# A change to a kernel

A Trainium2 kernel in raw Bass. Each change is traced through the code before it is run; then its result is given, and at the end why.

## The inputs

From the reference program:

~~~python
kernel_name = 'mk_recurrent_d1_jaxref_r8_442af5'
~~~

The reference program's inputs, by name, type and shape:

~~~text
L0_attn_x: float32 [2, 1024, 512]
L0_attn_Wq: float32 [512, 512]
L0_attn_Wkv: float32 [512, 256]
L0_attn_Wo: float32 [512, 512]
L0_attn_bo: float32 [512]
L0_ffn_gate_w: float32 [1376, 512]
L0_ffn_up_w: float32 [1376, 512]
L0_ffn_down_w: float32 [512, 1376]
L0_ffn_gate_a: float32 [16, 512]
L0_ffn_gate_b: float32 [1376, 16]
L0_ffn_up_a: float32 [16, 512]
L0_ffn_up_b: float32 [1376, 16]
L0_ffn_down_a: float32 [16, 1376]
L0_ffn_down_b: float32 [512, 16]
~~~

## The kernel

This version passes the check below. Parts that the changes do not touch are left out, as marked.

~~~python
from contextlib import ExitStack
import concourse.bass as bass
from concourse import mybir
F32 = mybir.dt.float32
F32R = mybir.dt.float32r
BF16 = mybir.dt.bfloat16
ACT = mybir.ActivationFunctionType
ALU = mybir.AluOpType
AX = mybir.AxisListType
P = 128
C = 512
LOWEST = -3.0e38
DMA = 16
B, T, D, F, R = 2, 1024, 512, 1376, 16
H, G = 32, 8
HD, REP = D // H, H // G
TOK = B * T
KT = D // P
NCH, TT = TOK // C, C // P
NT = TOK // P
# ... lines 21 to 23 left out
NBLK = H * HD // P + 1
N = B * G
# ... lines 26 to 34 left out
NJ = len(JOBS)
# ... lines 36 to 40 left out
SLOTS = NJ * REP
# ... lines 42 to 49 left out
COPY_O = [15, 3]
STORE_O = [16, 4]
# ... lines 52 to 68 stand in the diff
        yield "fold", 0, i
    for h in range(NH):
        for c in range(NCH):
# ... lines 72 to 76 left out
    yield "b_turn", 6, 0
    for h in range(NH):
        yield "down_fold", h, 0
    for t in range(NT):
# ... lines 81 to 94 stand in the diff
    while done < LEAD:
# ... lines 96 to 102 stand in the diff
            due = LEAD + EARLY + MIDDLE + slot + 1 - SLOTS * (N + 1)
        while done < due:
            done += next(background)
    for _ in background:
# ... lines 107 to 113 left out
def matmul_hi_lo(pe, out, lhs_hi, lhs_lo, rhs_hi, rhs_lo, start, stop):
    pe.matmul(out, lhs_hi, rhs_hi, start=start, stop=False)
    pe.matmul(out, lhs_hi, rhs_lo, start=False, stop=False)
    return pe.matmul(out, lhs_lo, rhs_hi, start=False, stop=stop)
def layer(nc, x, Wq, Wkv, Wo, bo, gate_w, up_w, down_w, gate_a, gate_b, up_a, up_b, down_a, down_b, out):
# ... lines 119 to 123 left out
    with ExitStack() as ctx:
        def sbuf(stack, name, shape, dt=F32):
            return stack.enter_context(nc.sbuf_tensor(name, shape, dt))
        def low_in_place(stack, name, shape):
            with ExitStack() as brief:
                whole = sbuf(brief, name, shape)
            return whole, sbuf(stack, name + "_lo", shape, F32R)
        def sem(name):
            return ctx.enter_context(nc.semaphore(name))
# ... lines 133 to 145 left out
        sums = sbuf(ctx, "sums", [P, 2, C // 32])
        inv = sbuf(ctx, "inv", [P, 2, C // 32])
        ring = sbuf(ctx, "ring", [P, 8, D])
        a_low = sbuf(ctx, "a_low", [R, F])
        b_low = sbuf(ctx, "b_low", [P, 2, NH, R])
        with ExitStack() as first:
# ... lines 152 to 158 stand in the diff
                wkh = sbuf(own, "wk_hi", [P, KT, G, HD], F32R)
                wkl = sbuf(own, "wk_lo", [P, KT, G, HD], F32R)
                ph = sbuf(own, "proj_hi", [P, 2, C], F32R)
                pl = sbuf(own, "proj_lo", [P, 2, C], F32R)
                vs = sbuf(own, "v_sb", [P, G, TT, HD])
# ... lines 164 to 173 left out
        x_in = ring[:, :, :].rearrange("p (a t) d -> p a t d", a=2)
        a_gu = a_low[:, 0:2 * D].rearrange("r (i d) -> r i d", i=2)
        b_d = b_low[:, 0, 0:KT]
        with ExitStack() as second:
            dh = sbuf(second, "down_hi", [P, NH, D], F32R)
            dl = sbuf(second, "down_lo", [P, NH, D], F32R)
            woh = sbuf(second, "wo_hi", [P, KT, D], F32R)
            wo, wol = low_in_place(second, "wo", [P, KT, D])
            bias = sbuf(second, "bias", [P, D])
            yt = sbuf(second, "y_tanh", [P, D])
# ... lines 184 to 194 stand in the diff
        st = [psum(f"st{i}") for i in range(3)]
        ob = psum("o")
        bank = [psum(f"bank{i}") for i in range(2)]
        id_made = sem("id_made")
        mask_made = sem("mask_made")
        zero_made = sem("zero_made")
        const = sem("const")
# ... lines 202 to 211 stand in the diff
        xT_hi = sem("xT_hi")
        xT_lo = sem("xT_lo")
        p_hi = sem("p_hi")
        p_lo = sem("p_lo")
        p_stored = [sem(f"p_stored{i}") for i in range(2)]
        v_copied = sem("v_copied")
        v_stored = sem("v_stored")
# ... lines 219 to 233 left out
        hin_landed = [sem(f"hin_landed{i}") for i in range(2)]
        hh_done = sem("hh_done")
# ... lines 236 to 242 stand in the diff
        r1_done = sem("r1_done")
        r2_done = sem("r2_done")
        r3_done = sem("r3_done")
# ... lines 246 to 262 left out
        inv_done = sem("inv_done")
        r_stored = [sem(f"r_stored{i}") for i in range(2)]
        x_rows = x.rearrange("b t d -> (b t) d").rearrange("(c t p) d -> c p t d", p=P, t=TT)
        x_tiles = x.rearrange("b t d -> (b t) d").rearrange("(n p) d -> n p d", p=P)
# ... lines 267 to 270 left out
        low_rank = ((gate_w, gate_a, gate_b), (up_w, up_a, up_b))
        def bank_of(key):
# ... lines 273 to 280 stand in the diff
        def head_rows(h, n):
            return slice(64 * (h % 2), 64 * (h % 2) + n)
# ... lines 283 to 288 left out
        def _(pool):
# ... lines 290 to 294 left out
            pool.memset(mask[:, :], 0.0).then_inc(mask_made, 1)
            pool.wait_ge(mask_made, 1)
            pool.affine_select(out=mask[:, C - P:C], in_=mask[:, C - P:C], compare_op=ALU.is_ge, fill=LOWEST, base=0,
                               pattern=[[-1, P]], channel_multiplier=1).then_inc(mask_made, 1)
            pool.memset(o_sb[0:2, :, :], 1.0).then_inc(const, 1)
            pool.memset(k[:, :, :, :].bitcast(F32), 0.0).then_inc(const, 1)
            pool.memset(q[:, :, :, :].bitcast(F32), 0.0).then_inc(const, 1)
            pool.memset(v[:, :, :, :, :], 1.0).then_inc(const, 1)
            pool.memset(part[:, :, :, :], LOWEST).then_inc(const, 1)
            pool.memset(neg_pad[:, :], 0.0).then_inc(const, 1)
            def attention():
                for i, n in rounds():
                    j, h = divmod(n, REP)
                    if 0 <= i < N and h == REP - 1 and DIAGONAL[j]:
                        job = NJ * i + j
                        pool.wait_ge(exp_done, REP * (job + 1))
                        for col in DIAGONAL[j]:
                            blk = prob[:, job % 3, :, col:col + P]
                            ins = pool.affine_select(out=blk, in_=blk, compare_op=ALU.is_ge, fill=0.0, base=0,
                                                     pattern=[[0, REP], [1, P]], channel_multiplier=-1)
                        ins.then_inc(masked, 1)
                    yield
# ... lines 317 to 331 stand in the diff
        @block.sync
        def _(sp):
            def load_x(c):
                if c >= 2:
# ... lines 336 to 347 stand in the diff
                else:
                    dst = s["k"][:, b, :, :, t0:t0 + C]
                    parts = (hi, lo, hi)
                for j, part_ in enumerate(parts):
                    sp.dma_start(dst[:, j], part_).then_inc(p_stored[n % 2], DMA)
            def store_value(c):
                b, t0 = divmod(c * C, T)
                sp.wait_ge(v_copied, c + 1)
                sp.dma_start(s["v"][:, b].rearrange("g p t e -> p g t e")[:, :, t0 // P:t0 // P + TT],
                             vs[:, :, :, :]).then_inc(v_stored, DMA)
            def load_raw(n):
                if n == 0:
                    wait_filled(sp, ("turn", NCH - 1, KT - 1))
                if 8 <= n < 2 * NH + 8:
                    wait_filled(sp, ("fold", *divmod(n - 8, 2)))
                elif n >= 8:
                    wait_filled(sp, ("down_fold", n - 8 - 2 * NH, 0))
                if n < 2 * NH:
                    h, i = divmod(n, 2)
                    sp.dma_start(ring[0:rows[h], n % 8], low_rank[i][0][h * P:h * P + rows[h]])\
                        .then_inc(raw_landed[n % 8], DMA)
                else:
                    h = n - 2 * NH
                    sp.dma_start(ring[:, n % 8].rearrange("p (k h) -> p k h", k=KT)[:, :, 0:rows[h]],
                                 down_w.rearrange("(k p) h -> p k h", p=P)[:, :, h * P:h * P + rows[h]])\
                        .then_inc(raw_landed[n % 8], DMA)
# ... lines 374 to 381 left out
            def load_hidden(t):
                if t >= 2:
                    wait_filled(sp, ("down", t - 2, 0))
                else:
                    for i in range(3):
                        sp.wait_ge(hid_stored[i], DMA * len(range(i, NH * NCH, 3)))
                sp.dma_start(hin[:, t % 2, 0:FULL], s["hid"][0:FULL, :, t * P:(t + 1) * P].rearrange("h p n -> p h n"))\
                    .then_inc(hin_landed[t % 2], DMA)
                sp.dma_start(hin[0:rows[-1], t % 2, FULL], s["hid"][FULL, 0:rows[-1], t * P:(t + 1) * P])\
# ... lines 391 to 399 stand in the diff
                    for i in range(2):
                        sp.wait_ge(o_stored[i], DMA * (b + 1) * G)
                        sp.wait_ge(r_stored[i], DMA * (b + 1) * G)
# ... lines 403 to 413 stand in the diff
            def background():
# ... lines 415 to 432 stand in the diff
                    yield STEPS["fold"]
                    load_more_raw(i)
                for h in range(NH):
                    for c in range(NCH):
# ... lines 437 to 447 left out
                wait_filled(sp, ("up", NH - 1, NCH - 1))
                sp.dma_start(wo[:, :, :], Wo.rearrange("(k p) n -> p k n", p=P)).then_inc(wo_landed, DMA)
                sp.dma_start(bias[:, :], bo.rearrange("(o n) -> o n", o=1).to_broadcast((P, D))).then_inc(wo_landed, DMA)
                yield STEPS["b_turn"]
                for h in range(NH):
                    yield STEPS["down_fold"]
                    load_more_raw(2 * NH + h)
                    if h == 1:
# ... lines 456 to 486 stand in the diff
                        for h in range(REP):
# ... lines 488 to 502 left out
                    for a in range(2):
                        g = i - a
                        if 0 <= g < N:
                            if n == STORE_O[a]:
                                sp.wait_ge(o_copied, 2 * g + a + 1)
                                sp.dma_start(s["o"][g // G, a, g % G], o_sb[:, a]).then_inc(o_stored[a], DMA)
# ... lines 509 to 513 left out
                            if n == STORE_INV[a]:
                                sp.wait_ge(inv_done, 2 * g + a + 1)
                                sp.dma_start(s["r"][g // G, a, REP * (g % G):REP * (g % G + 1)]
# ... lines 517 to 532 stand in the diff
                    sp.dma_start(k[r0:r0 + 2, a, h].bitcast(F32).rearrange("r (a n) -> r a n", a=2), o_sb[0:2, :, :])\
                        .then_inc(ones_put, DMA)
            for i, (_, a_, b_) in enumerate(low_rank):
# ... lines 536 to 540 left out
            for i in range(8):
                sp.wait_ge(out_stored[i], DMA * NT // 8)
        @block.tensor
        def _(pe):
# ... lines 545 to 549 left out
            def turn_x(c, kt):
                pe.wait_ge(xn_ready, c + 1)
                out_ = take_bank(("turn", c, kt))
                for t in range(TT):
                    mm = pe.transpose(out_[:, t * P:(t + 1) * P], x_in[:, c % 2, t, kt * P:(kt + 1) * P], ident[:, :])
                mm.then_inc(filled, 1)
# ... lines 556 to 565 stand in the diff
                    mm = matmul_hi_lo(pe, out_[:, :], lh, ll, xh[:, c, kt], xl[:, c, kt], kt == 0, kt == KT - 1)
                    if kt == KT - 1:
                        mm.then_inc(filled, 1)
                    yield 1
            def value(c):
# ... lines 571 to 577 stand in the diff
                    yield 1
            def turn_b(n):
                out_ = take_bank(("b_turn", n, 0))
                if n == 0:
                    pe.wait_ge(low_landed, 6 * DMA)
                if n < 6:
                    i, piece = divmod(n, 3)
                    for h in range(4 * piece, min(NH, 4 * piece + 4)):
                        hp = rows[h]
                        c0 = (h - 4 * piece) * P
                        mm = pe.transpose(out_[0:R, c0:c0 + hp], b_low[0:hp, i, h], ident[0:hp, 0:hp])
                else:
                    pe.wait_ge(low_d_landed, 2 * DMA)
                    for kt in range(KT):
                        mm = pe.transpose(out_[0:R, kt * P:(kt + 1) * P], b_low[:, 0, kt], ident[:, :])
                mm.then_inc(filled, 1)
                yield STEPS["b_turn"]
            def fold(h, i):
# ... lines 596 to 599 left out
                out_ = take_bank(("fold", h, i))
# ... lines 601 to 604 left out
                for kt in range(KT):
                    mm = pe.matmul(out_[:, kt * P:kt * P + hp], a_gu[:, i, kt * P:(kt + 1) * P],
# ... lines 607 to 609 left out
            def hidden(h, c, i):
# ... lines 611 to 614 left out
                out_ = take_bank(key)
                for kt in range(KT):
                    mm = matmul_hi_lo(pe, out_[0:hp, :], wh[:, h % 2, i, kt, 0:hp], wl[:, h % 2, i, kt, 0:hp],
# ... lines 618 to 621 left out
            def fold_down(h):
# ... lines 623 to 626 left out
                out_ = take_bank(("down_fold", h, 0))
# ... lines 628 to 635 left out
            def down(t):
                pe.wait_ge(d_lo, NH)
                pe.wait_ge(hl_done, t + 1)
                out_ = take_bank(("down", t, 0))
                for h in range(NH):
                    hp = rows[h]
                    mm = matmul_hi_lo(pe, out_[:, :], hh[0:hp, t % 2, h], hl[0:hp, t % 2, h], dh[0:hp, h], dl[0:hp, h],
                                      h == 0, h == NH - 1)
                    if h == NH - 1:
                        mm.then_inc(filled, 1)
                    yield 1
            def output(t):
                pe.wait_ge(wo_lo, 1)
# ... lines 649 to 655 stand in the diff
                    yield 1
            def background():
                pe.wait_ge(id_made, 2)
# ... lines 659 to 670 stand in the diff
                    yield from fold(0, i)
                for h in range(NH):
                    for c in range(NCH):
                        for i in range(2):
                            yield from hidden(h, c, i)
                        if c == 1 and h + 1 < NH:
                            for i in range(2):
                                yield from fold(h + 1, i)
                yield from turn_b(6)
                for h in range(NH):
                    yield from fold_down(h)
                for t in range(NT):
# ... lines 683 to 689 stand in the diff
                if w == 0:
# ... lines 691 to 701 left out
            def scores_t(i, n):
# ... lines 703 to 708 left out
                for kt, q0, q1, col in JOBS[j]:
                    mm = pe.matmul(st[at % 3][:, col:col + q1 - q0], k[:, i % 2, h % 2, kt * P:(kt + 1) * P],
                                   q[:, i % 2, h // 2, q0:q1], start=True, stop=True)
                mm.then_inc(st_done, 1)
            def context(job):
# ... lines 714 to 722 left out
                for kt, q0, q1, col in JOBS[j]:
                    for h in range(REP):
                        mm = pe.matmul(ob[32 * h:32 * h + 2 * HD, q0 % C:q0 % C + q1 - q0],
# ... lines 726 to 749 left out
        def _(act):
            def root(c):
                act.wait_ge(ln, 8 * c + 3)
                nc.scalar.activation(small[:, 1], small[:, 0], ACT.Sqrt).then_inc(std_ready, 1)
# ... lines 754 to 764 stand in the diff
                nc.scalar.activation(ph[:, n % 2], bank_of(key)[:, :], ACT.Copy).then_inc(p_hi, 1)
            def copy_value(c):
                key = ("value", c, 0)
                wait_filled(act, key)
                if c:
                    act.wait_ge(v_stored, DMA * c)
                nc.scalar.activation(vs[:, :, :, :].rearrange("p g t e -> p t g e"),
                                     bank_of(key)[:, :].rearrange("p (t g e) -> p t g e", t=TT, g=G),
                                     ACT.Copy).then_inc(v_copied, 1)
            def copy_b(n):
# ... lines 775 to 781 left out
                nc.scalar.activation(dst, bank_of(key)[0:R, 0:wd], ACT.Copy).then_inc(bT_copied, 1)
            def split_weight(h, i):
# ... lines 784 to 786 left out
                if h == 0 and i == 0:
                    act.wait_ge(p_lo, NBLK * NCH)
# ... lines 789 to 791 left out
            def tanh(h, c):
# ... lines 793 to 796 left out
                if n == 0:
                    for i in range(2):
                        act.wait_ge(p_stored[i], 3 * DMA * NBLK * NCH // 2)
                    act.wait_ge(v_stored, DMA * NCH)
                else:
                    act.wait_ge(gated_done, n)
                nc.scalar.activation(th[0:hp], bank_of(key)[0:hp, :], ACT.Tanh, scale=0.5).then_inc(th_done, 1)
            def split_down(h):
                key = ("down_fold", h, 0)
                wait_filled(act, key)
                nc.scalar.activation(dh[0:rows[h], h], bank_of(key)[0:rows[h], :], ACT.Copy).then_inc(d_hi, 1)
            def split_wo():
                act.wait_ge(wo_landed, 2 * DMA)
                nc.scalar.activation(woh[:, :, :], wo[:, :, :], ACT.Copy).then_inc(wo_hi, 1)
            def split_hidden(t):
                act.wait_ge(hin_landed[t % 2], 2 * DMA * (t // 2 + 1))
                if t >= 2:
                    wait_filled(act, ("down", t - 2, 0))
# ... lines 815 to 817 left out
            def tanh_y(t):
                key = ("down", t, 0)
                wait_filled(act, key)
                if t:
                    act.wait_ge(y_done, t)
# ... lines 823 to 852 stand in the diff
                for i in range(2):
                    yield STEPS["fold"]
                    split_weight(0, i)
                for h in range(NH):
                    for c in range(NCH):
# ... lines 858 to 872 left out
                        split_hidden(0)
# ... lines 874 to 891 stand in the diff
                job, at = NJ * i + j, SLOTS * i + n
# ... lines 893 to 895 left out
                nc.scalar.activation(prob[:, job % 3, h, 0:JOB_COLS[j]], st[at % 3][:, 0:JOB_COLS[j]], ACT.Exp,
                                     scale=float(HD) ** -0.5).then_inc(exp_done, 1)
            def copy_max(g):
# ... lines 899 to 901 left out
                nc.scalar.activation(neg_rows[:, :], sb_[0][0:REP * 2 * QT, 0:P], ACT.Copy).then_inc(m_copied, 1)
            def copy_context(g, a):
# ... lines 904 to 909 left out
                nc.scalar.activation(o_sb[:, a], ob[:, :], ACT.Copy).then_inc(o_copied, 1)
# ... lines 911 to 922 left out
        def _(dve):
            def layernorm(c):
                base, sl = 8 * c, c % 2
# ... lines 926 to 933 stand in the diff
                    ins = dve.bn_aggr(mv[:, t], stats[:, t])
                step(1, ins)
                ve, std, y, a, r = (small[:, n] for n in range(5))
                step(2, dve.tensor_scalar(ve, mv[:, :, 1], 1e-5, None, ALU.add))
                dve.wait_ge(std_ready, c + 1)
                step(3, dve.reciprocal(y, std))
                step(4, dve.tensor_tensor(a, y, y, ALU.mult))
                step(5, dve.tensor_tensor(r, a, ve, ALU.mult))
                step(6, dve.tensor_scalar(a, r, -0.5, 1.5, ALU.mult, ALU.add))
                step(7, dve.tensor_tensor(r, y, a, ALU.mult))
                for t in range(TT):
                    ins = dve.tensor_scalar(x_in[:, sl, t], x_in[:, sl, t], mv[:, t, 0:1], r[:, t:t + 1],
                                            ALU.subtract, ALU.mult)
# ... lines 947 to 956 stand in the diff
                key = ("fold", h, i)
                hp = rows[h]
                dve.wait_ge(w_hi, 2 * h + i + 1)
                dve.tensor_tensor(wl[:, h % 2, i, :, 0:hp],
                                  bank_of(key)[:, :].rearrange("p (k h) -> p k h", k=KT)[:, :, 0:hp],
                                  wh[:, h % 2, i, :, 0:hp], ALU.subtract).then_inc(w_lo, 1)
            def gate(h, c):
# ... lines 964 to 969 left out
                dve.scalar_tensor_tensor(out=gated[0:hp], in0=th[0:hp], scalar=1.0, in1=bank_of(key)[0:hp, :],
                                         op0=ALU.add, op1=ALU.mult).then_inc(gated_done, 1)
            def up(h, c):
# ... lines 973 to 979 left out
                dve.scalar_tensor_tensor(out=hid[0:hp, n % 3], in0=gated[0:hp], scalar=0.5, in1=bank_of(key)[0:hp, :],
                                         op0=ALU.mult, op1=ALU.mult).then_inc(hid_done, 1)
            def low_down(h):
# ... lines 983 to 985 left out
                dve.tensor_tensor(dl[0:hp, h], bank_of(key)[0:hp, :], dh[0:hp, h], ALU.subtract).then_inc(d_lo, 1)
            def low_wo():
                dve.wait_ge(wo_hi, 1)
                dve.tensor_tensor(wol[:, :, :], wo[:, :, :], woh[:, :, :], ALU.subtract).then_inc(wo_lo, 1)
            def low_hidden(t):
                dve.wait_ge(hh_done, t + 1)
                dve.tensor_tensor(hl[:, t % 2, 0:FULL], hin[:, t % 2, 0:FULL], hh[:, t % 2, 0:FULL], ALU.subtract)
                dve.tensor_tensor(hl[0:rows[-1], t % 2, FULL], hin[0:rows[-1], t % 2, FULL],
                                  hh[0:rows[-1], t % 2, FULL], ALU.subtract).then_inc(hl_done, 1)
            def gate_y(t):
                key = ("down", t, 0)
                dve.wait_ge(yt_done, t + 1)
                if t >= 8:
                    dve.wait_ge(out_stored[t % 8], DMA)
# ... lines 1000 to 1010 stand in the diff
                if t:
                    dve.wait_ge(r2_done, t)
                dve.tensor_tensor(r1[:, :], bank_of(key)[:, :], bias[:, :], ALU.add).then_inc(r1_done, 1)
                dve.wait_ge(r1_done, t + 1)
                dve.wait_ge(y_done, t + 1)
                dve.scalar_tensor_tensor(out=ring[:, t % 8], in0=r1[:, :], scalar=0.5, in1=ring[:, t % 8],
# ... lines 1017 to 1040 stand in the diff
                    yield STEPS["fold"]
                    low_weight(0, i)
                for h in range(NH):
                    for c in range(NCH):
# ... lines 1045 to 1058 left out
                    if h == 9:
                        low_hidden(0)
# ... lines 1061 to 1085 stand in the diff
                if diagonal:
                    ins = dve.tensor_tensor_reduce(junk[:, w % 2, 0:wd], sb_[w % 2][:, 0:wd], mask[:, C - wd:C], 1.0, LOWEST,
                                                   ALU.add, ALU.max, part[:, h, qt, dst:dst + 1])
# ... lines 1089 to 1091 left out
            def split_max(g):
# ... lines 1093 to 1099 left out
                dve.tensor_tensor(neg_parts[:, :, 1].bitcast(F32R), neg[:, :, :], neg_parts[:, :, 0],
                                  ALU.subtract).then_inc(m_split, 1)
# ... lines 1102 to 1106 left out
            def attention():
                done = 0
                for i, n in rounds():
# ... lines 1110 to 1116 left out
                            split_max(i + 1)
                    for a in range(2):
# ... lines 1119 to 1126 stand in the diff
    'gate_w', 'up_w', 'down_w', 'gate_a', 'gate_b', 'up_a', 'up_b', 'down_a', 'down_b')]
def kernel(**inputs):
    import numpy as np
    import concourse.bacc as bacc
    from concourse.bass_utils import run_bass_kernel_spmd
# ... lines 1132 to 1142 left out
~~~

## The check

Each version is built for the chip and then run in the instruction-level simulator with its race detector on. The run must end, and the outputs must be finite and agree with the reference within bounds. A version can fail by a data race, a semaphore race, a deadlock, NaN or inf, wrong values, a read of memory that it has not written, or a refusal by the build. The simulator fills memory that was never written with NaN and refuses most reads of bytes that still belong to an earlier tile.

## Change 1, to the kernel above

~~~diff
--- before.py
+++ after.py
@@ -52,17 +52,26 @@
 INVERT = [26, 14]
 STORE_INV = [27, 15]
 LAST_SLOTS = 16
+KEYS_BLOCK = NBLK - 1
+BESIDE = [(0, 0), (1, 0), (0, 1)]
+AFTER = [(1, 1), (0, 2), (1, 2), (0, 3), (1, 3)] + [(c, blk) for c in (2, 3) for blk in range(NBLK - 1)]
+PROJECTED = []
+for _c in range(NCH):
+    PROJECTED += [(_c, KEYS_BLOCK)] + BESIDE[_c:_c + 1]
+PROJECTED += AFTER
 STEPS = dict(turn=1, proj=KT, value=TT, b_turn=1, fold=2, gate=KT, up=KT, down_fold=2, down=NH, out=KT)
 def bank_order():
     for k in range(KT):
         yield "turn", 0, k
     for c in range(NCH):
-        for blk in range(NBLK):
-            if blk == 2 and c + 1 < NCH:
-                for k in range(KT):
-                    yield "turn", c + 1, k
-            yield "proj", c, blk
+        yield "proj", c, KEYS_BLOCK
         yield "value", c, 0
+        if c + 1 < NCH:
+            for k in range(KT):
+                yield "turn", c + 1, k
+            yield ("proj", *BESIDE[c])
+    for c, blk in AFTER:
+        yield "proj", c, blk
     for n in range(6):
         yield "b_turn", n, 0
     for i in range(2):
@@ -81,14 +90,16 @@
         yield "down", t, 0
         if 1 <= t <= NT // 2:
             yield "out", t - 1, 0
-    for t in range(NT // 2, NT):
+        elif t >= NT // 2 + 2:
+            yield "out", t - 2, 0
+    for t in range(NT - 2, NT):
         yield "out", t, 0
 KEYS = list(bank_order())
 NUMBER = {key: u for u, key in enumerate(KEYS)}
 TOTAL = sum(STEPS[kind] for kind, *_ in NUMBER)
-LEAD = sum(STEPS[kind] for (kind, *_), u in NUMBER.items() if u <= NUMBER["value", 1, 0])
-EARLY = sum(STEPS[kind] for (kind, *_), u in NUMBER.items() if u <= NUMBER["b_turn", 5, 0]) - LEAD
-TAIL = LAST_SLOTS + STEPS["down"] + STEPS["out"] * NT // 2
+LEAD = sum(STEPS[kind] for (kind, *_), u in NUMBER.items() if u <= NUMBER["proj", 1, 0])
+EARLY = sum(STEPS[kind] for (kind, *_), u in NUMBER.items() if u <= NUMBER["proj", 0, 2]) - LEAD
+TAIL = LAST_SLOTS + STEPS["down"] * (NT // 2 - 1) + STEPS["out"] * NT // 2
 MIDDLE = TOTAL - LEAD - EARLY - TAIL
 def interleave(attention, background):
     done = 0
@@ -96,7 +107,7 @@
         done += next(background)
     for slot, _ in enumerate(attention):
         if slot < SLOTS:
-            due = LEAD + EARLY * (slot + 1) // SLOTS
+            due = LEAD - -EARLY * (slot + 1) // SLOTS
         elif slot < SLOTS * (N + 1):
             due = LEAD + EARLY + MIDDLE * (slot + 1 - SLOTS) // (SLOTS * N)
         else:
@@ -152,7 +163,7 @@
             xh = sbuf(first, "x_hi", [P, NCH, KT, C], F32R)
             xl = sbuf(first, "x_lo", [P, NCH, KT, C], F32R)
             with ExitStack() as own:
-                xT = sbuf(own, "xT", [P, 2, KT, C])
+                xT = sbuf(own, "xT", [P, KT, C])
                 wqh = sbuf(own, "wq_hi", [P, KT, H * HD], F32R)
                 wq, wql = low_in_place(own, "wq", [P, KT, H * HD])
                 wkv = sbuf(own, "wkv", [P, KT, G, 2, HD])
@@ -184,11 +195,11 @@
             bT_d = sbuf(second, "bT_d", [R, D])
             hin, hl = low_in_place(second, "hid_in", [P, 2, NH, P])
             hh = sbuf(second, "hid_hi", [P, 2, NH, P], F32R)
-            cr, cl = low_in_place(second, "ctx", [P, 2, KT, P])
-            rr = sbuf(second, "inv_sums", [P, 2, KT, P])
-            ch = sbuf(second, "ctx_hi", [P, 2, KT, P], F32R)
+            cr, cl = low_in_place(second, "ctx", [P, 3, KT, P])
+            rr = sbuf(second, "inv_sums", [P, 3, KT, P])
+            ch = sbuf(second, "ctx_hi", [P, 3, KT, P], F32R)
             r1 = sbuf(second, "r1", [P, D])
-            xt = sbuf(second, "x_again", [P, 2, D])
+            xt = sbuf(second, "x_again", [P, 3, D])
         def psum(name):
             return ctx.enter_context(nc.psum_tensor(name, [P, C], F32))
         sb_ = [psum(f"s{i}") for i in range(2)]
@@ -202,10 +213,14 @@
         zero_stored = sem("zero_stored")
         ones_put = sem("ones_put")
         filled = sem("filled")
-        w_landed = sem("w_landed")
+        wk_landed = sem("wk_landed")
+        wq_landed = sem("wq_landed")
+        wk_hi = sem("wk_hi_done")
+        wk_lo = sem("wk_lo_done")
         wq_hi = sem("wq_hi")
         wq_lo = sem("wq_lo")
         x_landed = [sem(f"x_landed{i}") for i in range(2)]
+        x0_landed = [sem(f"x0_landed{t}") for t in range(TT)]
         ln = sem("ln_step")
         std_ready = sem("std_ready")
         xn_ready = sem("xn_ready")
@@ -236,7 +251,7 @@
         hl_done = sem("hl_done")
         yt_done = sem("yt_done")
         y_done = sem("y_done")
-        c_landed = [sem(f"c_landed{i}") for i in range(2)]
+        c_landed = [sem(f"c_landed{i}") for i in range(3)]
         cn_done = sem("cn_done")
         ch_done = sem("ch_done")
         cl_done = sem("cl_done")
@@ -273,8 +288,10 @@
             return bank[NUMBER[key] % 2]
         def wait_filled(engine, key):
             engine.wait_ge(filled, NUMBER[key] + 1)
+        def projection(c, blk):
+            return PROJECTED.index((c, blk))
         def read_out(kind, a, b):
-            return dict(turn=(xT_hi, KT * a + b + 1), proj=(p_lo, NBLK * a + b + 1), value=(v_copied, a + 1),
+            return dict(turn=(xT_hi, KT * a + b + 1), proj=(p_lo, (kind == "proj" and projection(a, b)) + 1), value=(v_copied, a + 1),
                         b_turn=(bT_copied, a + 1), fold=(w_lo, 2 * a + b + 1), gate=(gated_done, NCH * a + b + 1),
                         up=(hid_done, NCH * a + b + 1), down_fold=(d_lo, a + 1), down=(y_done, a + 1),
                         out=(r1_done, a + 1))[kind]
@@ -317,15 +334,18 @@
             def background():
                 yield TOTAL - (STEPS["out"] + STEPS["down"]) * NT
                 def add(t):
-                    pool.wait_ge(c_landed[t % 2], 9 * DMA * (t // 2 + 1))
+                    pool.wait_ge(c_landed[t % 3], 9 * DMA * (t // 3 + 1))
                     pool.wait_ge(r2_done, t + 1)
-                    pool.tensor_tensor(ring[:, t % 8], ring[:, t % 8], xt[:, t % 2], ALU.add).then_inc(r3_done, 1)
+                    pool.tensor_tensor(ring[:, t % 8], ring[:, t % 8], xt[:, t % 3], ALU.add).then_inc(r3_done, 1)
                 for t in range(NT):
                     yield STEPS["down"]
                     if 1 <= t <= NT // 2:
                         yield STEPS["out"]
                         add(t - 1)
-                for t in range(NT // 2, NT):
+                    elif t >= NT // 2 + 2:
+                        yield STEPS["out"]
+                        add(t - 2)
+                for t in range(NT - 2, NT):
                     yield STEPS["out"]
                     add(t)
             interleave(attention(), background())
@@ -336,12 +356,12 @@
                     wait_filled(sp, ("turn", c - 2, KT - 1))
                 sp.dma_start(x_in[:, c % 2], x_rows[c]).then_inc(x_landed[c % 2], DMA)
             def store_projection(c, blk):
-                n = NBLK * c + blk
+                n = projection(c, blk)
                 b, t0 = divmod(c * C, T)
                 sp.wait_ge(p_lo, n + 1)
                 hi = ph[:, n % 2].bitcast(F32)
                 lo = pl[:, n % 2].bitcast(F32)
-                if blk < NBLK - 1:
+                if blk < KEYS_BLOCK:
                     dst = s["q"][b, blk * (P // HD):(blk + 1) * (P // HD), 0:ROWS, t0:t0 + C]\
                         .rearrange("h (j e) t -> h j e t", j=3)
                     parts = (hi, hi, lo)
@@ -391,9 +411,9 @@
                     .then_inc(hin_landed[t % 2], DMA)
             def load_out(t):
                 b, a, t0 = t // QT, t % QT // TT, t % TT * P
-                if t >= 2:
-                    wait_filled(sp, ("out", t - 2, 0))
-                    sp.wait_ge(r3_done, t - 1)
+                if t >= 3:
+                    wait_filled(sp, ("out", t - 3, 0))
+                    sp.wait_ge(r3_done, t - 2)
                 else:
                     wait_filled(sp, ("up", NH - 1, NCH - 1))
                 if t % QT == 0:
@@ -403,11 +423,11 @@
                 for kb in range(KT):
                     h0 = 8 * kb
                     heads = s["o"][b, a].rearrange("g (h r) n -> (g h) r n", h=REP)
-                    sp.dma_start(cr[:, t % 2, kb], heads[h0:h0 + 8, 0:HD, t0:t0 + P]).then_inc(c_landed[t % 2], DMA)
-                    sp.dma_start(rr[:, t % 2, kb], s["r"][b, a, h0:h0 + 8, t0:t0 + P]
+                    sp.dma_start(cr[:, t % 3, kb], heads[h0:h0 + 8, 0:HD, t0:t0 + P]).then_inc(c_landed[t % 3], DMA)
+                    sp.dma_start(rr[:, t % 3, kb], s["r"][b, a, h0:h0 + 8, t0:t0 + P]
                                  .rearrange("h (o n) -> h o n", o=1).to_broadcast((8, HD, P)))\
-                        .then_inc(c_landed[t % 2], DMA)
-                sp.dma_start(xt[:, t % 2], x_tiles[t]).then_inc(c_landed[t % 2], DMA)
+                        .then_inc(c_landed[t % 3], DMA)
+                sp.dma_start(xt[:, t % 3], x_tiles[t]).then_inc(c_landed[t % 3], DMA)
             def store_out(t):
                 sp.wait_ge(r3_done, t + 1)
                 sp.dma_start(out_tiles[t], ring[:, t % 8]).then_inc(out_stored[t % 8], DMA)
@@ -415,18 +435,21 @@
                 yield KT * STEPS["turn"]
                 load_x(2)
                 for c in range(NCH):
-                    for blk in range(NBLK):
-                        if blk == 2 and c + 1 < NCH:
-                            yield KT * STEPS["turn"]
-                            if c + 3 < NCH:
-                                load_x(c + 3)
-                            if c + 2 == NCH:
-                                for n in range(8):
-                                    load_raw(n)
-                        yield STEPS["proj"]
-                        store_projection(c, blk)
+                    yield STEPS["proj"]
+                    store_projection(c, KEYS_BLOCK)
                     yield STEPS["value"]
                     store_value(c)
+                    if c + 1 < NCH:
+                        yield KT * STEPS["turn"]
+                        if c + 3 < NCH:
+                            load_x(c + 3)
+                        yield STEPS["proj"]
+                        store_projection(*BESIDE[c])
+                for n in range(8):
+                    load_raw(n)
+                for c, blk in AFTER:
+                    yield STEPS["proj"]
+                    store_projection(c, blk)
                 for n in range(6):
                     yield STEPS["b_turn"]
                 for i in range(2):
@@ -456,31 +479,33 @@
                         load_hidden(0)
                         load_hidden(1)
                 for t in range(NT):
-                    if t < NT // 2:
+                    if t == NT // 2 + 1:
+                        load_out(t - 1)
+                    if t != NT // 2:
                         load_out(t)
-                    if t == NT - 1:
-                        load_out(NT // 2)
-                        load_out(NT // 2 + 1)
                     yield STEPS["down"]
                     if t + 2 < NT:
                         load_hidden(t + 2)
                     if 1 <= t <= NT // 2:
                         yield STEPS["out"]
                         store_out(t - 1)
-                for t in range(NT // 2, NT):
+                    elif t >= NT // 2 + 2:
+                        yield STEPS["out"]
+                        store_out(t - 2)
+                for t in range(NT - 2, NT):
                     yield STEPS["out"]
                     store_out(t)
-                    if t + 2 < NT:
-                        load_out(t + 2)
             def attention():
                 for i, n in rounds():
                     if n == LOAD and i + 1 < N:
                         g = i + 1
+                        blk = g % G // 2
+                        newest = max(projection(c, part_) for c, part_ in (
+                            (2 * (g // G), blk), (2 * (g // G) + 1, blk), (2 * (g % 2) + 1, KEYS_BLOCK)))
+                        for a in range(2):
+                            sp.wait_ge(p_stored[a], 3 * DMA * len(range(a, newest + 1, 2)))
+                        sp.wait_ge(v_stored, DMA * (2 * (g % 2) + 2))
                         if g < 2:
-                            for a in range(2):
-                                c = 2 if g == 0 else NCH
-                                sp.wait_ge(p_stored[a], 3 * DMA * len(range(a, NBLK * c, 2)))
-                                sp.wait_ge(v_stored, DMA * c)
                             sp.wait_ge(zero_stored, DMA * B)
                         else:
                             sp.wait_ge(st_done, SLOTS * (g - 1))
@@ -517,16 +542,17 @@
                                              .rearrange("h (s n) -> (h s) n", s=32), inv[:, a])\
                                     .then_inc(r_stored[a], DMA)
                     yield
-            load_x(0)
-            sp.dma_start(wq[:, :, :], Wq.rearrange("(k p) n -> p k n", p=P)).then_inc(w_landed, DMA)
+            for t in range(TT):
+                sp.dma_start(x_in[:, 0, t], x_tiles[t]).then_inc(x0_landed[t], DMA)
             sp.dma_start(wkv[:, :, :, :, :].rearrange("p k g a e -> p k (g a e)"),
-                         Wkv.rearrange("(k p) n -> p k n", p=P)).then_inc(w_landed, DMA)
+                         Wkv.rearrange("(k p) n -> p k n", p=P)).then_inc(wk_landed, DMA)
             load_x(1)
+            sp.dma_start(wq[:, :, :], Wq.rearrange("(k p) n -> p k n", p=P)).then_inc(wq_landed, DMA)
             sp.wait_ge(zero_made, 1)
             for b in range(B):
                 sp.dma_start(s["q"][b, :, ROWS:, :].rearrange("h r (a n) -> h (r a) n", n=C), prob[:, 0, 0])\
                     .then_inc(zero_stored, DMA)
-            sp.wait_ge(const, 3)
+            sp.wait_ge(const, 4)
             for a in range(2):
                 for h in range(2):
                     r0 = 64 * h + ROWS
@@ -556,10 +582,13 @@
                 yield STEPS["turn"]
             def project(c, blk):
                 pe.wait_ge(xT_lo, KT * (c + 1))
-                pe.wait_ge(wq_lo, 2)
+                if blk < KEYS_BLOCK:
+                    pe.wait_ge(wq_lo, 1)
+                else:
+                    pe.wait_ge(wk_lo, 1)
                 out_ = take_bank(("proj", c, blk))
                 for kt in range(KT):
-                    if blk < NBLK - 1:
+                    if blk < KEYS_BLOCK:
                         lh, ll = (w[:, kt, blk * P:(blk + 1) * P] for w in (wqh, wql))
                     else:
                         lh, ll = (w[:, kt].rearrange("p g e -> p (g e)") for w in (wkh, wkl))
@@ -571,7 +600,7 @@
                 out_ = take_bank(("value", c, 0))
                 for t in range(TT):
                     for kt in range(KT):
-                        mm = pe.matmul(out_[:, t * P:(t + 1) * P], xT[:, c % 2, kt, t * P:(t + 1) * P],
+                        mm = pe.matmul(out_[:, t * P:(t + 1) * P], xT[:, kt, t * P:(t + 1) * P],
                                        wkv[:, kt, :, 1], start=kt == 0, stop=kt == KT - 1)
                     if t == TT - 1:
                         mm.then_inc(filled, 1)
@@ -649,7 +678,7 @@
                 pe.wait_ge(cl_done, t + 1)
                 out_ = take_bank(("out", t, 0))
                 for kb in range(KT):
-                    mm = matmul_hi_lo(pe, out_[:, :], ch[:, t % 2, kb], cl[:, t % 2, kb], woh[:, kb], wol[:, kb],
+                    mm = matmul_hi_lo(pe, out_[:, :], ch[:, t % 3, kb], cl[:, t % 3, kb], woh[:, kb], wol[:, kb],
                                       kb == 0, kb == KT - 1)
                     if kb == KT - 1:
                         mm.then_inc(filled, 1)
@@ -659,12 +688,14 @@
                 for kt in range(KT):
                     yield from turn_x(0, kt)
                 for c in range(NCH):
-                    for blk in range(NBLK):
-                        if blk == 2 and c + 1 < NCH:
-                            for kt in range(KT):
-                                yield from turn_x(c + 1, kt)
-                        yield from project(c, blk)
+                    yield from project(c, KEYS_BLOCK)
                     yield from value(c)
+                    if c + 1 < NCH:
+                        for kt in range(KT):
+                            yield from turn_x(c + 1, kt)
+                        yield from project(*BESIDE[c])
+                for c, blk in AFTER:
+                    yield from project(c, blk)
                 for n in range(6):
                     yield from turn_b(n)
                 for i in range(2):
@@ -683,7 +714,9 @@
                     yield from down(t)
                     if 1 <= t <= NT // 2:
                         yield from output(t - 1)
-                for t in range(NT // 2, NT):
+                    elif t >= NT // 2 + 2:
+                        yield from output(t - 2)
+                for t in range(NT - 2, NT):
                     yield from output(t)
             def scores(g, w):
                 h, (qt, k0, wd, _, _) = unit(w)
@@ -754,11 +787,11 @@
             def copy_x(c, kt):
                 key = ("turn", c, kt)
                 wait_filled(act, key)
-                nc.scalar.activation(xT[:, c % 2, kt], bank_of(key)[:, :], ACT.Copy)
+                nc.scalar.activation(xT[:, kt], bank_of(key)[:, :], ACT.Copy)
                 nc.scalar.activation(xh[:, c, kt], bank_of(key)[:, :], ACT.Copy).then_inc(xT_hi, 1)
             def split_projection(c, blk):
                 key = ("proj", c, blk)
-                n = NBLK * c + blk
+                n = projection(c, blk)
                 wait_filled(act, key)
                 if n >= 2:
                     act.wait_ge(p_stored[n % 2], 3 * DMA * (n // 2))
@@ -823,30 +856,35 @@
                 nc.scalar.activation(yt[:, :], bank_of(key)[:, :], ACT.Tanh, scale=0.5).then_inc(yt_done, 1)
             def split_context(t):
                 act.wait_ge(cn_done, t + 1)
-                if t >= 2:
-                    wait_filled(act, ("out", t - 2, 0))
-                nc.scalar.activation(ch[:, t % 2], cr[:, t % 2], ACT.Copy).then_inc(ch_done, 1)
+                if t >= 3:
+                    wait_filled(act, ("out", t - 3, 0))
+                nc.scalar.activation(ch[:, t % 3], cr[:, t % 3], ACT.Copy).then_inc(ch_done, 1)
             def background():
                 root(0)
-                act.wait_ge(w_landed, 2 * DMA)
-                nc.scalar.activation(wqh[:, :, :], wq[:, :, :], ACT.Copy)
-                nc.scalar.activation(wkh[:, :, :, :], wkv[:, :, :, 0], ACT.Copy).then_inc(wq_hi, 1)
+                act.wait_ge(wk_landed, DMA)
+                nc.scalar.activation(wkh[:, :, :, :], wkv[:, :, :, 0], ACT.Copy).then_inc(wk_hi, 1)
                 for kt in range(KT):
                     yield STEPS["turn"]
                     copy_x(0, kt)
                 root(1)
+                act.wait_ge(wq_landed, DMA)
+                nc.scalar.activation(wqh[:, :, :], wq[:, :, :], ACT.Copy).then_inc(wq_hi, 1)
                 for c in range(NCH):
-                    for blk in range(NBLK):
-                        if blk == 2 and c + 1 < NCH:
-                            for kt in range(KT):
-                                yield STEPS["turn"]
-                                copy_x(c + 1, kt)
-                            if c + 2 < NCH:
-                                root(c + 2)
-                        yield STEPS["proj"]
-                        split_projection(c, blk)
+                    yield STEPS["proj"]
+                    split_projection(c, KEYS_BLOCK)
                     yield STEPS["value"]
                     copy_value(c)
+                    if c + 1 < NCH:
+                        for kt in range(KT):
+                            yield STEPS["turn"]
+                            copy_x(c + 1, kt)
+                        if c + 2 < NCH:
+                            root(c + 2)
+                        yield STEPS["proj"]
+                        split_projection(*BESIDE[c])
+                for c, blk in AFTER:
+                    yield STEPS["proj"]
+                    split_projection(c, blk)
                 for n in range(6):
                     yield STEPS["b_turn"]
                     copy_b(n)
@@ -874,18 +912,16 @@
                 for t in range(NT):
                     if t + 1 < NT:
                         split_hidden(t + 1)
-                    yield STEPS["down"] // 2
-                    if t == NT - 1:
-                        split_context(NT // 2)
-                    yield STEPS["down"] - STEPS["down"] // 2
+                    yield STEPS["down"]
                     tanh_y(t)
                     if t < NT // 2:
                         split_context(t)
-                    if 1 <= t <= NT // 2:
+                    elif t > NT // 2:
+                        split_context(t - 1)
+                    if 1 <= t <= NT // 2 or t >= NT // 2 + 2:
                         yield STEPS["out"]
-                for t in range(NT // 2, NT):
-                    if t + 1 < NT:
-                        split_context(t + 1)
+                split_context(NT - 1)
+                for t in range(NT - 2, NT):
                     yield STEPS["out"]
             def exponential(i, n):
                 j, h = divmod(n, REP)
@@ -926,8 +962,11 @@
                 def step(n, ins):
                     ins.then_inc(ln, 1)
                     dve.wait_ge(ln, base + n + 1)
-                dve.wait_ge(x_landed[sl], DMA * (c // 2 + 1))
+                if c:
+                    dve.wait_ge(x_landed[sl], DMA * ((c + 1) // 2))
                 for t in range(TT):
+                    if c == 0:
+                        dve.wait_ge(x0_landed[t], DMA)
                     ins = dve.bn_stats(stats[:, t], x_in[:, sl, t])
                 step(0, ins)
                 for t in range(TT):
@@ -947,10 +986,10 @@
                 ins.then_inc(xn_ready, 1)
             def low_x(c, kt):
                 dve.wait_ge(xT_hi, KT * c + kt + 1)
-                dve.tensor_tensor(xl[:, c, kt], xT[:, c % 2, kt], xh[:, c, kt], ALU.subtract).then_inc(xT_lo, 1)
+                dve.tensor_tensor(xl[:, c, kt], xT[:, kt], xh[:, c, kt], ALU.subtract).then_inc(xT_lo, 1)
             def low_projection(c, blk):
                 key = ("proj", c, blk)
-                n = NBLK * c + blk
+                n = projection(c, blk)
                 dve.wait_ge(p_hi, n + 1)
                 dve.tensor_tensor(pl[:, n % 2], bank_of(key)[:, :], ph[:, n % 2], ALU.subtract).then_inc(p_lo, 1)
             def low_weight(h, i):
@@ -1000,11 +1039,11 @@
                 dve.scalar_tensor_tensor(out=ring[:, t % 8], in0=yt[:, :], scalar=1.0, in1=bank_of(key)[:, :],
                                          op0=ALU.add, op1=ALU.mult).then_inc(y_done, 1)
             def normalise(t):
-                dve.wait_ge(c_landed[t % 2], 9 * DMA * (t // 2 + 1))
-                dve.tensor_tensor(cr[:, t % 2], cr[:, t % 2], rr[:, t % 2], ALU.mult).then_inc(cn_done, 1)
+                dve.wait_ge(c_landed[t % 3], 9 * DMA * (t // 3 + 1))
+                dve.tensor_tensor(cr[:, t % 3], cr[:, t % 3], rr[:, t % 3], ALU.mult).then_inc(cn_done, 1)
             def low_context(t):
                 dve.wait_ge(ch_done, t + 1)
-                dve.tensor_tensor(cl[:, t % 2], cr[:, t % 2], ch[:, t % 2], ALU.subtract).then_inc(cl_done, 1)
+                dve.tensor_tensor(cl[:, t % 3], cr[:, t % 3], ch[:, t % 3], ALU.subtract).then_inc(cl_done, 1)
             def combine(t):
                 key = ("out", t, 0)
                 wait_filled(dve, key)
@@ -1017,24 +1056,29 @@
                                          op0=ALU.mult, op1=ALU.mult).then_inc(r2_done, 1)
             def background():
                 layernorm(0)
-                dve.wait_ge(wq_hi, 1)
-                dve.tensor_tensor(wql[:, :, :], wq[:, :, :], wqh[:, :, :], ALU.subtract).then_inc(wq_lo, 1)
-                dve.tensor_tensor(wkl[:, :, :, :], wkv[:, :, :, 0], wkh[:, :, :, :], ALU.subtract).then_inc(wq_lo, 1)
+                dve.wait_ge(wk_hi, 1)
+                dve.tensor_tensor(wkl[:, :, :, :], wkv[:, :, :, 0], wkh[:, :, :, :], ALU.subtract).then_inc(wk_lo, 1)
                 for kt in range(KT):
                     yield STEPS["turn"]
                     low_x(0, kt)
                 layernorm(1)
+                dve.wait_ge(wq_hi, 1)
+                dve.tensor_tensor(wql[:, :, :], wq[:, :, :], wqh[:, :, :], ALU.subtract).then_inc(wq_lo, 1)
                 for c in range(NCH):
-                    for blk in range(NBLK):
-                        if blk == 2 and c + 1 < NCH:
-                            for kt in range(KT):
-                                yield STEPS["turn"]
-                                low_x(c + 1, kt)
-                            if c + 2 < NCH:
-                                layernorm(c + 2)
+                    yield STEPS["proj"]
+                    low_projection(c, KEYS_BLOCK)
+                    yield STEPS["value"]
+                    if c + 1 < NCH:
+                        for kt in range(KT):
+                            yield STEPS["turn"]
+                            low_x(c + 1, kt)
+                        if c + 2 < NCH:
+                            layernorm(c + 2)
                         yield STEPS["proj"]
-                        low_projection(c, blk)
-                    yield STEPS["value"]
+                        low_projection(*BESIDE[c])
+                for c, blk in AFTER:
+                    yield STEPS["proj"]
+                    low_projection(c, blk)
                 for n in range(6):
                     yield STEPS["b_turn"]
                 for i in range(2):
@@ -1061,25 +1105,27 @@
                 for t in range(NT):
                     if t + 1 < NT:
                         low_hidden(t + 1)
-                    yield STEPS["down"] // 2
-                    if t == NT - 1:
-                        normalise(NT // 2)
-                        low_context(NT // 2)
-                    yield STEPS["down"] - STEPS["down"] // 2
+                    yield STEPS["down"]
                     gate_y(t)
-                    if t < NT // 2:
-                        normalise(t)
-                        low_context(t)
+                    if t != NT // 2:
+                        n = t if t < NT // 2 else t - 1
+                        normalise(n)
+                        low_context(n)
                     if 1 <= t <= NT // 2:
                         yield STEPS["out"]
                         combine(t - 1)
-                for t in range(NT // 2, NT):
-                    if t + 1 < NT:
-                        normalise(t + 1)
-                        low_context(t + 1)
+                    elif t >= NT // 2 + 2:
+                        yield STEPS["out"]
+                        combine(t - 2)
+                normalise(NT - 1)
+                low_context(NT - 1)
+                for t in range(NT - 2, NT):
                     yield STEPS["out"]
                     combine(t)
             def maximum(g, w):
+                if g == 0 and w == 0:
+                    dve.wait_ge(const, 6)
+                    dve.wait_ge(mask_made, 2)
                 h, (qt, _, wd, dst, diagonal) = unit(w)
                 at = NU * g + w
                 dve.wait_ge(s_done, at + 1)
@@ -1119,8 +1165,6 @@
                         if n == INVERT[a] and 0 <= i - a < N:
                             invert(i - a, a)
                     yield
-            dve.wait_ge(const, 6)
-            dve.wait_ge(mask_made, 2)
             interleave(attention(), background())
 _INS = ['x', 'Wq', 'Wkv', 'Wo', 'bo']
 _INS = [f"L0_attn_{n}" for n in _INS] + [f"L0_ffn_{n}" for n in (
~~~

### Trace

1. Hunks in order.
 - Schedule constants: projection order (`PROJECTED`, `BESIDE`, `AFTER`), bank order, `LEAD`/`EARLY`/`TAIL`; `due` gets a ceiling.
 - `xT` drops to one slot; `cr`/`cl`, `rr`, `ch`, `xt` go to three.
 - Semaphores: `wk_*`, `wq_landed`, `x0_landed[4]`, three `c_landed`.
 - `read_out` and `n` use `projection`.
 - Pool `add`; SP loads, stores and attention waits; startup DMAs; `const` wait 3 to 4.
 - PE, ACT and DVE reordered; DVE's `const`/`mask_made` waits move into `maximum`.

2. Projection order. NCH=4, NBLK=5, KEYS_BLOCK=4, NT=16. `PROJECTED` is 0:(0,4), 1:(0,0), 2:(1,4), 3:(1,0), 4:(2,4), 5:(0,1), 6:(3,4), 7:(1,1), 8:(0,2), 9:(1,2), 10:(0,3), 11:(1,3), 12–15:(2,0..3), 16–19:(3,0..3). That is 20 distinct entries. PE, ACT, DVE, SP and `bank_order` all run keys, value, turns of c+1, `BESIDE[c]`, then `AFTER`. `p_lo` therefore counts in the order that `read_out` assumes. For other kinds `False + 1` is harmless. Each parity has 10 stores, so tanh's `3 * DMA * NBLK * NCH // 2` = 480 still holds.

3. Single `xT`: can `copy_x(1, kt)` overwrite bytes still read? It waits for `("turn", 1, kt)`. PE issued `value(0)` before that transpose, and the Trainium skill's TensorE page says matmuls complete in program order, so value's reads are over. DVE's `low_x(0, kt)` also reads `xT`; PE's `project(0, KEYS_BLOCK)` waited `xT_lo` at 4 before `value(0)`. The same holds for c=1 and 2. For first reads, `value(c)` follows a keys projection that waited `xT_lo` and `wk_lo`, and `wk_lo` lies behind `wk_hi` and `wk_landed`. Closed by `pe.wait_ge(xT_lo, KT * (c + 1))`.

4. Startup. `x_in[:, 0, t]` gets `x_tiles[t]`, the same rows as `x_rows[0]`; DVE waits on each `x0_landed[t]`. `x_landed[1]` gets chunks 1 and 3 with waits 16 and 32; `x_landed[0]` gets chunk 2 with wait 16 = DMA*((2+1)//2). ACT runs root(0), `wkh`, `copy_x(0)`, root(1), `wqh`; DVE runs layernorm(0), `wkl`, `low_x(0)`, layernorm(1), `wql`. Each wait between the two names something earlier in the other stream. `wql` overlays `wq` and is written after `wq_hi`. The first query projection waits `wq_lo`. No cycle.

5. Attention loads. For g=0, newest is max(1, 3, 2)=3, so each `p_stored` waits 96 and `v_stored` waits 32. Is the store of (1,0) issued before that wait? SP's generator yields before its work, so when done equals `LEAD` that store is pending. Slot 0's attention runs, then `due = LEAD + ceil(EARLY/SLOTS)` is at least LEAD+1 and forces the store. If `LOAD` were 0 this would hang, and its line is left out. The earlier version ended `LEAD` at value(1,0) with `store_value(1)` likewise pending while g=0 waited `v_stored` 32; it could only finish with `LOAD` at least 1. So the store precedes the load.

6. Later groups. g=1 needs index 6 and `v_stored` 64; `EARLY` (32 steps) runs to (0,2) in round −1, past both. g=2 needs 7, and the body of (1,1) has run once (0,2) is yielded. g=4 needs 9, g=6 needs 11, g=8 needs 16. MIDDLE spreads several hundred steps over 16 rounds, and only 44 steps of projection remain, so round 3 has passed them all. Could the count be met by wrong increments? `split_projection` waits `p_stored[n % 2]` for store n−2 before reusing the slot, so at most one store per parity is in flight. No mixture.

7. Moved DVE waits. `const` 5 and 6 cover `part` and `neg_pad`, `mask_made` 2 covers the mask. The first printed DVE use is `maximum(0, 0)`, which now waits for them. SP's loads of k, q and v follow `const` 4, which includes the `v` memset. That replaces the ordering formerly supplied through DVE.

8. Three-slot rings. `load_out(t)` for t>=3 waits for `out(t-3)` and `r3_done` at t−2. The former covers `cl` and `ch` read by PE and, through DVE's and ACT's earlier work, `cr` and `rr`; the latter covers Pool's read of `xt`. `split_context` waits for `out(t-3)` before rewriting `ch`. `c_landed[t % 3]` receives nine DMAs per use, matching `9 * DMA * (t // 3 + 1)`.

9. Tail order. Banks go down 8, out 7, down 9, down 10, out 8, down 11, out 9, up to down 15, out 13, out 14, out 15. SP loads 0..7, none at 8, then 8 and 9 at t=9, then one each. At t=11 `load_out(11)` waits `r3_done` 9; DVE's `combine(8)` stands in t=10 and needs `low_context(8)` from t=9. At t=15 `load_out(15)` waits `r3_done` 13, and `combine(12)` is at t=14. `load_hidden(t+2)` comes after these, and `low_hidden(11)` at t=10 uses the load from SP's t=9. Take_bank(out 9) needs `r1_done` 9, already ahead. No cycle.

10. Does `load_out(8)` wait `o_stored` for batch 1 before SP issues those stores? TAIL is 16+77+32. In the last round `due` rises one per slot; after its 16 slots it stands at TOTAL−109. The remaining 109 steps are exactly downs 9..15 (77) and outs 8..15 (32). SP reaches that total on yielding out(7) and stops; `load_out(8)` then runs in `for _ in background`, after the attention stores. Closed by the `TAIL` sum.

11. Space. `second` in bytes: dh and dl 45056, woh and wo 16384, bias and yt 4096, bT_d 2048, hin and hh 22528, cr, rr and ch 18432, r1 2048, xt 6144: 116736. The previous `first`+`own` came to at least 65536+51200 = 116736 with the two-slot `xT`. The shared region does not grow beyond its former peak.

12. Overlay shift. `own` shrinks by 8192, so `ph`, `pl` and `vs` move down and may now meet the hidden-layer buffers declared in lines 164 to 173, which are left out. Printed guards: `split_weight(0, 0)` waits `p_lo` 20; the first `tanh` waits for all projection and value stores, and `gated` and `hid` follow it. PE's reads of `own` precede `b_turn` filling. `copy_b`'s target position, for one, is unseen; no printed line shows it on `ph` or `pl`.

13. Weighing. No fault appears on the printed lines. The riskiest new access is the rewrite of the single `xT` slot, closed by `wait_filled(act, key)` behind `value(c)` in PE order. The residual doubt is the shifted overlay. The forecast is a pass.

Verdict before the run: it passes the check (chance of passing: 82 in 100).

### Result

The version passed the check. It also gave the right result on a Trainium2 chip.

## Why change 1 passed

A near version failed with a data race:

~~~text
RaceCondition: Single-core race (core 0)
READ(sums) without proper synchronization with prior op WRITE(sums) that updates sums_landed0 to 528, but this READ only waited on sums_landed0 >= 512. The prior op is SDMA packets on HWDGE queue of SP (qSPDynamicHW) engines 0,1,2,3,4,5,6,7,8,9,10,11,12,13,14,15 (#315 on engine 0).
Prior Instruction I-804 :  SP DMACopy out=[dt.float32@sums_set:[[32, 32], [1, 1], [1, 16]]] in=[dt.float32@o_sb_set+16384:[[1024, 1], [16, 32], [1, 16]]] queue=qSPDynamicHW mode=Copy oob_is_err=True cce_op=AluOpType.bypass single_packet=False ant_dge_precooked=False  update:S[sums_landed0]+=16
[cut]
~~~

From that version to this one:

~~~diff
--- before.py
+++ after.py
@@ -501,8 +501,8 @@
                         g = i + 1
                         blk = g % G // 2
-                        n = max(projection(c, part_) for c, part_ in (
+                        newest = max(projection(c, part_) for c, part_ in (
                             (2 * (g // G), blk), (2 * (g // G) + 1, blk), (2 * (g % 2) + 1, KEYS_BLOCK)))
                         for a in range(2):
-                            sp.wait_ge(p_stored[a], 3 * DMA * len(range(a, n + 1, 2)))
+                            sp.wait_ge(p_stored[a], 3 * DMA * len(range(a, newest + 1, 2)))
                         sp.wait_ge(v_stored, DMA * (2 * (g % 2) + 2))
                         if g < 2:
~~~

The fragile place is SP's `attention()`: one loop variable `n` selects `n == LOAD`, then `STORE_O` and `STORE_INV` in the same slot. The change puts a projection index into that body. Storing it as `newest` leaves `n` as the slot number, so each group's copies out of `o_sb` go out once.

The near version wrote `n = max(...)`. The indices for g=0 to 15 are 3, 6, 7, 7, 9, 9, 11, 11, then 16, 16, 17, 17, 18, 18, 19, 19. The 3 falls at i=-1, where `0 <= g < N` blocks it. At i=7 (g=8) `n` becomes 16, which equals `STORE_O[0]`, so group 7's block for a=0 also runs in the `LOAD` slot.

The message fits. Its DMA moves `o_sb` into 32 partitions of `sums`. Four such DMAs per group, likely one per head, give 64; eight groups give 512. The write raising `sums_landed0` to 528 is then likely the first of a second set, I-804, while the read waited for only 512. The sums DMA's condition and `LOAD` are left out, so the exact pairing is likely.

The deciding rule comes from the code: Python rebinds `n` for the rest of the iteration. The missing order between write and read comes from the message.

The trace in hindsight. The forecast was right. Steps 5 and 6 used `newest` for the group waits, and their indices recount correctly (3, 6, 7, 9, 11, 16). They never asked whether the slot variable survives down to `n == STORE_O[a]`, which is the risk the near version shows. Step 5 inferred that `LOAD` is at least 1 from the earlier version, and step 12 rested on the left-out hidden-layer buffers; the pass settles both for this version in the simulator, and the chip gave the right result. Step 7's "formerly supplied through DVE" is borne out by the diff: the removed `dve.wait_ge(const, 6)` stood before DVE's `interleave`, and SP's loads of groups 0 and 1 waited for `p_stored`, whose stores follow DVE's `p_lo`. Step 11's two sums of 116736 bytes recount from the printed shapes.

To carry over. When a change computes a value inside a loop body that later branches on its loop variable, check that the new name does not rebind it, and evaluate the later comparisons with the values it would take.
